# A change to a kernel

A Trainium2 kernel in raw Bass. Each change is traced through the code before it is run; then its result is given, and at the end why.

## The inputs

From the reference program:

~~~python
kernel_name = 'mk_adaln_ffn_d1_seqx_r2_b56b73'
~~~

The reference program's inputs, by name, type and shape:

~~~text
x: float32 [16, 512, 512]
fside_Bx1x1024x16_0: float32 [16, 1, 512, 16]
cond_1024: float32 [16, 512]
L0_cond_W: float32 [512, 512]
L0_cond_fc_bias: float32 [512]
L0_ffn_w_router: float32 [512, 16]
L0_ffn_b_router: float32 [16]
L0_ffn_w1: float32 [2048, 512]
L0_ffn_b1: float32 [2048]
L0_ffn_w2: float32 [512, 2048]
L0_ffn_b2: float32 [512]
~~~

## The kernel

This version passes the check below. Parts that the changes do not touch are left out, as marked.

~~~python
from contextlib import ExitStack
import concourse.bass as bass
from concourse import mybir
P = 128
NB = 16
NTOK = 512
D = 512
NE = 16
KC = D // P
TOPK = 4
ROWS = NB * NTOK
TILE = 512
FULL = (ROWS * TOPK - NE * (TILE - 1) + TILE - 1) // TILE
HALF = TILE // 2
HALVES = (ROWS * TOPK - FULL * TILE + NE * (HALF - 1)) // HALF
NTILE = FULL + (HALVES + 1) // 2
SLOTS = 4 * NB
LAG = 30
RING = 12
LRING = RING * TILE
LREG = LRING + TILE // 2
W = D + 16
RANK = 16
SUM = 256
NSUM = ROWS // SUM
ZP = 6 * RANK
ZB = ZP + 2
WARM = 48
PRE = 46
SPARE = 40
MORE = 36, 39, 43, 55
FOUR = 42
EARLY = 12
AHEAD = EARLY + 8
PACED = SLOTS + 13
PRESPLIT = [*range(8), *range(12, NE), *range(8, 12)]
ALU = mybir.AluOpType
ACT = mybir.ActivationFunctionType
AX = mybir.AxisListType
F32 = mybir.dt.float32
F32R = mybir.dt.float32r
BF16 = mybir.dt.bfloat16
I32 = mybir.dt.int32
LOWRANK_SCALE = 1.0 / (512 * 16)
HI, LO = 0, 1
def unlocked_by(j):
    return (j + 19) // 4 - 1 if j < FULL else NB
def chunks(j):
    return 2 if j == NTILE - 1 and HALVES % 2 == 1 else 4
def experts(j):
    return 1 if j < FULL else chunks(j) // 2
def x_buffer(s):
    return s if s < 4 else s % 2
def x_in(s):
    return 16 if s < 4 else 16 * ((s - 4) // 2 + 2)
def row_buffer(b):
    return b % 3 if b < 6 else b % 2
def rows_sent(b):
    return 64 * sum(row_buffer(i) == row_buffer(b) for i in range(b + 1))
def rows_before(b):
    return max((i for i in range(b) if row_buffer(i) == row_buffer(b)), default=None)
def result_buffers():
    used, at = [], {}
    for j in range(NTILE):
        free = [0, 1] + [2] * (j <= SPARE) + [3] * (j >= MORE[0])
        free += [4] * (MORE[1] <= j < MORE[3]) + [5] * (MORE[2] <= j < MORE[3])
        used.append(min(free, key=lambda k: (at.get(k, -1), k)))
        at[used[-1]] = j
    return used
RESULT_BUFFER = result_buffers()
def result_buffer(j):
    return RESULT_BUFFER[j]
def presplit_in(s):
    n = 2 * (s - SLOTS - 3)
    if s > SLOTS + 8:
        n -= 4
    return range(n, n + 2) if SLOTS + 3 <= s < SLOTS + 13 and s not in (SLOTS + 9, SLOTS + 10) else ()
def results_sent(j):
    return 16 * sum(chunks(i) for i in range(j + 1) if result_buffer(i) == result_buffer(j))
def results_before(j):
    return max((i for i in range(j) if result_buffer(i) == result_buffer(j)), default=None)
def turn_counts():
    batch, tile, n, taken, bank = {}, {}, 0, [], []
    for s in range(LAG + NTILE):
        if 1 <= s <= SLOTS:
            batch[s - 1] = n
            taken.append(None)
            bank.append(n % 2)
            n += 1
        if 0 <= s - LAG + 1 < NTILE:
            for c in range(chunks(s - LAG + 1)):
                tile[s - LAG + 1, c] = n
                taken.append(len(tile))
                bank.append(n % 2 if s <= SLOTS else (len(tile) - 1) % 3)
                n += 1
    return batch, tile, taken, bank, last_users(bank)
def last_users(bank):
    return [max((m for m in range(n) if bank[m] == bank[n]), default=None) for n in range(len(bank))]
def result_banks():
    count = 4 * NTILE - 4 + chunks(NTILE - 1)
    first = 4 * (SLOTS - LAG)
    bank = [n % 2 if n < first else (n - first + 2) % 3 if n < 4 * FOUR else n % 4 for n in range(count)]
    return bank, last_users(bank)
TURN_BATCH, TURN_TILE, TAKEN, TURN_BANK, TURN_USER = turn_counts()
RESULT_BANK, RESULT_USER = result_banks()
def rows_in(j):
    return sum(16 * (experts(i) + 1) for i in range(j % 2, j + 1, 2))
def per_half(j):
    return sum(experts(i) for i in range(j + 1))
def adaln_ffn(nc, xT, xrow, fvT, fuT, cond, fc, wT, wrT, br, w1T, b1T, w2T, b2R, outT):
    with ExitStack() as ctx:
        def sb(name, shape, dt):
            return ctx.enter_context(nc.sbuf_tensor(name, shape, dt))
        def sem(name):
            return ctx.enter_context(nc.semaphore(name))
        xg = nc.dram_tensor("xg", (LREG * NE, W), F32, kind="Internal").ap()
        yt = nc.dram_tensor("yt", (ROWS * TOPK, D), F32, kind="Internal").ap()
        table = nc.dram_tensor("table", (P, 8), I32, kind="Internal").ap()
        gbd = nc.dram_tensor("gbd", (NB, D), F32, kind="Internal").ap()
        w1f = sb("w1f", [P, NE, D], F32)
        w2f = sb("w2f", [P, NE, D], F32)
        w1c = sb("w1c", [P, 2, D], F32R)
        w2c = sb("w2c", [P, 2, D], F32R)
        w2l_at = nc.sbuf_base
        w2l = sb("w2l", [P, NE, D], F32R)
        yspare = nc.alloc_sbuf_tensor_at("yspare", [P, 4, D], F32, offset=w2l_at + 8 * D * 4)
        xs = sb("xs", [P, 2, KC, 2, NTOK], F32R)
# ... lines 128 to 152 left out
        top = sb("top", [P, 4, 8], F32)
        rep = sb("rep", [P, 4, NE + 4], F32)
        keep = sb("keep", [P, 4, NE], BF16)
        msum = sb("msum", [P, NE], F32)
# ... lines 157 to 178 left out
        lay = [ctx.enter_context(nc.psum_tensor(f"lay{c}", [P, 512], F32)) for c in range(2)]
        trn = [ctx.enter_context(nc.psum_tensor(f"trn{c}", [P, 512], F32)) for c in range(2)]
        hid = ctx.enter_context(nc.psum_tensor("hid", [P, 512], F32))
        rps = ctx.enter_context(nc.psum_tensor("rps", [P, 512], F32))
        yps = [ctx.enter_context(nc.psum_tensor(f"yps{c}", [P, 512], F32)) for c in range(2)]
# ... lines 184 to 195 left out
        gs = stx[:, 2:4, :].rearrange("p n d -> p (n d)").rearrange("p (k t) -> p k t", k=KC)
        wls = w2l[:, 0:8, :].rearrange("p (k h) d -> p k h d", h=2)
        uw = w2l[0:ZB, 12, :]
        zs = w2l[0:ZB, 13, :]
        vw = w2l[:, 14, 0:KC * 6 * RANK].rearrange("p (k a h r) -> p k a h r", k=KC, a=3, h=2)
        w2h = xs[:, :, :, :, :].rearrange("p n k h t -> p (n k h) t")
        w1x = (w1c, w2c)
# ... lines 203 to 208 left out
        yin = ([w2h[:, 8 * m:8 * m + 8, :].bitcast(F32) for m in range(2)]
               + [w2l[:, 8 * m:8 * m + 8, :].bitcast(F32) for m in range(2)])
        xin = ([w2f[:, 2 * m:2 * m + 2, :] for m in range(8)]
               + [grow[:, n, 2 * m:2 * m + 2, 0:D] for n in range(2) for m in range(2)]
# ... lines 213 to 225 left out
        s_gr = [sem(f"s_gr_{n}") for n in range(2)]
        g_z, g_id, g_up, g_tok, g_k, g_s, g_pace = (
            sem(n) for n in ("g_z", "g_id", "g_up", "g_tok", "g_k", "g_s", "g_pace"))
        p_z, p_w, p_r, p_lt, p_rk, p_cnt, p_pos, p_tn, p_f1, p_y = (
            sem(n) for n in ("p_z", "p_w", "p_r", "p_lt", "p_rk", "p_cnt", "p_pos", "p_tn", "p_f1", "p_y"))
        a_wh, a_xh, a_v, a_u, a_z, a_gel, a_exp, a_tn, a_hv, a_hh, a_w1, a_w2, a_p2, a_one, a_y = (
            sem(n) for n in ("a_wh", "a_xh", "a_v", "a_u", "a_z", "a_gel", "a_exp", "a_tn", "a_hv", "a_hh",
                             "a_w1", "a_w2", "a_p2", "a_one", "a_y"))
# ... lines 234 to 236 left out
        v_sv, v_macc, v_ix, v_ta, v_tb, v_hl, v_w1, v_w2, v_p2, v_y, v_one, v_cnt, v_sum = (
            sem(n) for n in ("v_sv", "v_macc", "v_ix", "v_ta", "v_tb", "v_hl", "v_w1", "v_w2", "v_p2", "v_y", "v_one", "v_cnt", "v_sum"))
        block = ctx.enter_context(nc.Block())
        @block.sync
        def _(sp):
            def load_x(s):
                if s >= 4:
                    sp.wait_ge(v_xl, s - 3 if s < 6 else s - 1)
                sp.dma_start(stx[:, x_buffer(s), :], xT[s]).then_inc(s_x[x_buffer(s)], 16)
            def load_v(b):
                if b > 0:
                    sp.wait_ge(v_v, b)
                sp.dma_start(fv[:, :, :], fvT[b]).then_inc(s_fv, 16)
            def load_u(b):
                if b > 0:
                    sp.wait_ge(v_u, b)
                if b > 1:
                    sp.wait_ge(p_lt, b - 1)
                sp.dma_start(fu[0:ZP, :], fuT[b]).then_inc(s_fu, 16)
                sp.dma_start(fu[ZP:ZB, :], gbd[b:b + 1, :].broadcast_to([2, D])).then_inc(s_fu, 16)
# ... lines 257 to 274 left out
            def store_tiles(n):
                sp.wait_ge(v_tb, n + 1)
                if n == 0:
                    sp.wait_ge(s_t0, 16)
                else:
                    sp.wait_ge(s_tb, 16 * n)
                sp.reg_load(r_tab, tbase[0:1, 0:1])
                at = sp.snap(r_tab, min_val=0, max_val=P - NE)
                sp.dma_start(table[bass.DynSlice(at, NE), :], tval[:, :, :].rearrange("e h f -> e (h f)")).then_inc(s_tb, 16)
            def load_tile(j):
                b = unlocked_by(j)
                if j >= FULL:
                    sp.wait_ge(s_th, 32)
                    b = NB - 1
                else:
                    sp.wait_ge(s_tb, 16 * (b + 1))
                n, size = (experts(j), HALF) if j >= FULL else (1, TILE)
                at = []
                for h in range(n):
                    sp.reg_load(r[2 * (j % 2) + h], table[j:j + 1, 4 * h + 1:4 * h + 2])
                    at.append(sp.snap(r[2 * (j % 2) + h], min_val=0, max_val=LREG * NE - size))
                for i in range(b + 1):
                    if i + 3 > b or i == 5:
                        for q in range(4):
                            sp.wait_ge(s_sc[row_buffer(i)][q], rows_sent(i))
                if j >= FULL:
                    sp.wait_ge(s_pad, 16 * NE)
                if j < 2:
                    sp.wait_ge(v_wl, KC)
                else:
                    sp.wait_ge(p_tn, TURN_TILE[j - 2, 3] + 1)
                    sp.wait_ge(v_id, j - 1)
# ... lines 307 to 312 left out
            def load_sum(i):
                n = len(xin)
                if i >= n:
                    sp.wait_ge(v_sum, 2 * (i - n) + 2)
                sp.dma_start(xin[i % n], xrow[i * SUM:(i + 1) * SUM, :].rearrange(
                    "(p h) d -> p h d", p=P)).then_inc(s_xr[i % n], 16)
            def load_parts(i):
                sp.dma_start(yin[i % len(yin)], yt[i * SUM * TOPK:(i + 1) * SUM * TOPK, :].rearrange(
                    "(p r) d -> p r d", p=P)).then_inc(s_yin[i % len(yin)], 16)
            for s in range(LAG + NTILE):
                b, q = divmod(s, 4)
                j = s - LAG
                if s + 6 < SLOTS:
                    load_x(s + 6)
# ... lines 327 to 330 left out
                if 2 <= s < 2 + NE:
                    sp.dma_start(w1f[:, s - 2, :], w1T[s - 2]).then_inc(s_ws, 16)
                    sp.dma_start(w2f[:, s - 2, :], w2T[s - 2]).then_inc(s_ws, 16)
                if LAG <= s < LAG + 3 * NE and (s - LAG) % 3 == 0:
                    e = (s - LAG) // 3
                    sp.dma_start(xg[e * LREG:e * LREG + HALF, :],
                                 xrow.rearrange("r d -> (r d)")[0:HALF * W].rearrange("(r d) -> r d", d=W)
# ... lines 338 to 344 left out
                if s == SLOTS + 16:
                    sp.wait_ge(p_tn, TURN_BATCH[SLOTS - 1] + 1)
                    sp.wait_ge(v_ix, NB)
                    sp.wait_ge(v_p2, NE)
                    sp.wait_ge(v_w2, PRE)
                    sp.wait_ge(p_lt, NB)
                    sp.wait_ge(v_u, NB)
                    sp.dma_start(b2f[:, :], b2R).then_inc(s_b2, 16)
                if s == SLOTS + 16 + 8:
                    for n in (4, 5):
                        sp.wait_ge(s_y[n], results_sent(max(i for i in range(NTILE) if result_buffer(i) == n)))
                if SLOTS + 16 <= s < SLOTS + 16 + EARLY:
                    load_sum(s - SLOTS - 16)
            for n, j in enumerate((NTILE - 2, NTILE - 1)):
                sp.wait_ge(p_tn, TURN_TILE[j, chunks(j) - 1] + 1)
                sp.wait_ge(v_id, j + 1)
                for m in range(2):
                    load_sum(EARLY + 2 * n + m)
            sp.wait_ge(v_w1, per_half(NTILE - 1))
            for i in range(EARLY + 4, len(xin)):
                load_sum(i)
            sp.wait_ge(p_y, 4 * NTILE - 4 + chunks(NTILE - 1))
            for j in range(NTILE - 3, NTILE):
                sp.wait_ge(s_y[result_buffer(j)], results_sent(j))
            def load_last(h):
                sp.dma_start(yin[(NSUM - 1) % len(yin)][:, 4 * h:4 * h + 4, :],
                             yt[(NSUM - 1) * SUM * TOPK:NSUM * SUM * TOPK, :].rearrange(
                                 "(p r) d -> p r d", p=P)[:, 4 * h:4 * h + 4, :]).then_inc(s_last[h], 16)
            for i in range(len(yin)):
                load_parts(i)
            for i in range(NSUM - 1):
                sp.wait_ge(v_sum, 2 * i + 2)
                if i + len(yin) < NSUM - 1:
                    load_parts(i + len(yin))
                elif i + len(yin) == NSUM - 1:
                    for h in range(2):
                        load_last(h)
                sp.dma_start(outT[i * SUM:(i + 1) * SUM, :].rearrange("(p h) d -> p h d", p=P),
                             ys[:, i // 2 % 2, i % 2 * 2:i % 2 * 2 + 2, :]).then_inc(s_out[i % 4], 16)
                if i + len(xin) < NSUM:
                    load_sum(i + len(xin))
            i = NSUM - 1
            for h in range(2):
                sp.wait_ge(v_sum, 2 * i + 2 * h + 2)
                sp.dma_start(outT[i * SUM:(i + 1) * SUM, :].rearrange("(p h) d -> p h d", p=P)[:, h, :],
                             ys[:, i // 2 % 2, i % 2 * 2 + h, :]).then_inc(s_last[h], 16)
            for h in range(2):
                sp.wait_ge(s_last[h], 32)
            for n in range(4):
                sp.wait_ge(s_out[n], 16 * ((NSUM - 1 - n + 3) // 4))
        @block.gpsimd
        def _(pool):
            pool.memset(idf[:, :], 0.0).then_inc(g_z, 1)
            pool.memset(upper[:, :], 0.0).then_inc(g_z, 1)
            pool.memset(base[:, :], 0.0).then_inc(g_z, 1)
            pool.memset(tzero[:, :, 0:2], 0).then_inc(g_z, 1)
            pool.memset(tzero[:, :, 2:4], HALF).then_inc(g_z, 1)
            pool.wait_ge(g_z, 5)
            pool.affine_select(out=idf[:, :], in_=idf[:, :], compare_op=ALU.not_equal, fill=1.0, base=0,
                               pattern=[[-1, P]], channel_multiplier=1).then_inc(g_id, 1)
            pool.affine_select(out=upper[:, :], in_=upper[:, :], compare_op=ALU.is_ge, fill=1.0, base=0,
                               pattern=[[-1, P]], channel_multiplier=1).then_inc(g_up, 1)
            for p, each, first in ((0, LRING, 0), (32, HALF, HALF), (64, 0, 1)):
                pool.wait_ge(g_up, 1 + p // 32)
                pool.iota(base[p:p + 1, :], [[each, NE]], base=first, channel_multiplier=0,
                          allow_small_or_imprecise_dtypes=True).then_inc(g_up, 1)
            pool.wait_ge(g_up, 4)
            pool.iota(tokid[:, :], [[TOPK * P, SLOTS]], base=0, channel_multiplier=TOPK).then_inc(g_tok, 1)
            pool.iota(thr[:, :], [[TILE, NE]], base=TILE, channel_multiplier=0,
                      allow_small_or_imprecise_dtypes=True).then_inc(g_k, 1)
            pool.iota(ebase[:, :], [[0, 1]], base=HALF, channel_multiplier=LREG,
                      allow_small_or_imprecise_dtypes=True).then_inc(g_k, 1)
            pool.iota(place1[:, :], [[0, 1]], base=1, channel_multiplier=1,
                      allow_small_or_imprecise_dtypes=True).then_inc(g_k, 1)
            for values in (tval, hval):
                pool.iota(values[:, :, 0], [[0, 2]], base=0, channel_multiplier=1).then_inc(g_k, 1)
                pool.memset(values[:, :, 1:4], 0).then_inc(g_k, 1)
            pool.iota(twice[:, :], [[0, 1]], base=2 * 96, channel_multiplier=2,
                      allow_small_or_imprecise_dtypes=True).then_inc(g_k, 1)
            pool.iota(hoff[:, :], [[HALF, 2]], base=0, channel_multiplier=0,
                      allow_small_or_imprecise_dtypes=True).then_inc(g_k, 1)
            pool.iota(lim[:, :], [[LREG, NE]], base=LREG, channel_multiplier=0,
                      allow_small_or_imprecise_dtypes=True).then_inc(g_k, 1)
            pool.iota(order[:, :], [[1, 2]], base=0, channel_multiplier=2).then_inc(g_k, 1)
            pool.memset(sumk[:, :], 0.0).then_inc(g_s, 1)
            for k in range(KC):
                pool.wait_ge(g_s, k + 1)
                pool.affine_select(out=sumk[:, :], in_=sumk[:, :], compare_op=ALU.not_equal, fill=1.0, base=-2 * NE * k,
                                   pattern=[[-1, NE]], channel_multiplier=1).then_inc(g_s, 1)
            paced = [0]
            def stop():
                pool.memset(pace[:, :], 0.0).then_inc(g_pace, 1)
                paced[0] += 1
                pool.wait_ge(g_pace, paced[0])
            def place_rows(b, q):
                pool.wait_ge(v_ix, b + 1)
                j = 4 * (b - RING + 3) - 1
                if j >= 0:
                    pool.wait_ge(s_gr[j % 2], 32 * (j // 2 + 1))
                    pool.wait_ge(s_gr[1 - j % 2], 32 * ((j - 1) // 2 + 1))
                for k in range(TOPK):
                    pool.indirect_dma_start(
                        out=xg, out_offset=bass.IndirectOffsetOnAxis(ap=ix[:, row_buffer(b), q, k:k + 1], axis=0),
                        in_=grows[row_buffer(b)][:, q, :], in_offset=None).then_inc(s_sc[row_buffer(b)][q], 16)
            def place_halves():
                pool.wait_ge(v_tb, NB + 1)
                pool.wait_ge(s_tb, 16 * NB)
                for h in range(2):
                    pool.indirect_dma_start(out=table.rearrange("r (h f) -> (r h) f", h=2),
                                            out_offset=bass.IndirectOffsetOnAxis(ap=thalf[:, h:h + 1], axis=0),
                                            in_=hval[:, h, :], in_offset=None).then_inc(s_th, 16)
            def send(j, c):
                if c % 2 == 0:
                    pool.wait_ge(a_y, 2 * j + c // 2 + 1)
                else:
                    pool.wait_ge(v_y, 2 * j + c // 2 + 1)
                pool.indirect_dma_start(
                    out=yt, out_offset=bass.IndirectOffsetOnAxis(ap=ids[:, j % 8, c:c + 1], axis=0),
                    in_=yss[result_buffer(j)][:, c, :], in_offset=None, bounds_check=ROWS * TOPK - 1,
                    oob_is_err=False).then_inc(s_y[result_buffer(j)], 16)
                if j + LAG + 2 >= PACED and c == 1:
                    stop()
            for s in range(LAG + NTILE + 2):
                b, q = divmod(s, 4)
                j = s - LAG - 2
                first = s <= LAG + 2 or SLOTS + 3 <= s
                if 0 <= s - 7 < SLOTS and first:
                    place_rows((s - 7) // 4, (s - 7) % 4)
                if 0 <= j < NTILE:
                    for c in range(chunks(j)):
                        send(j, c)
                if 0 <= s - 7 < SLOTS and not first:
                    place_rows((s - 7) // 4, (s - 7) % 4)
                if s == 4 * (NB + 1) + 4:
                    place_halves()
        @block.scalar
        def _(act):
            r = [act.alloc_register(f"r_act{n}") for n in range(6)]
            def split_w(k):
                act.wait_ge(s_w[k], 16)
                act.activation(wls[:, k, HI, :], wst[:, k, :], ACT.Copy).then_inc(a_wh, 1)
            def split_x(s):
                b, q = divmod(s, 4)
                act.wait_ge(s_x[x_buffer(s)], x_in(s))
                if b >= 2:
                    act.wait_ge(p_w, 4 * (b - 1))
                act.activation(xs[:, b % 2, :, HI, q * P:(q + 1) * P],
                               stx[:, x_buffer(s), :].rearrange("p (k t) -> p k t", k=KC), ACT.Copy).then_inc(a_xh, 1)
            def split_v(b):
                act.wait_ge(s_fv, 16 * (b + 1))
                if b > 0:
                    act.wait_ge(p_z, b)
                act.activation(vw[:, :, :, HI, :], fv[:, :, :].unsqueeze(2).broadcast_to([P, KC, 3, RANK]),
                               ACT.Copy).then_inc(a_v, 1)
            def split_u(b):
                act.wait_ge(s_fu, 32 * (b + 1))
                if b > 0:
                    act.wait_ge(p_w, 4 * b)
                act.activation(uw[:, :], fu[0:ZB, :], ACT.Copy).then_inc(a_u, 1)
            def split_z(b):
                act.wait_ge(p_z, b + 1)
                if b > 0:
                    act.wait_ge(p_w, 4 * b)
                act.activation(zs[0:ZP, :], hid[0:ZP, :], ACT.Copy, scale=LOWRANK_SCALE).then_inc(a_z, 1)
            def gelu(s):
                b, q = divmod(s, 4)
                if rows_before(b) is not None:
                    act.wait_ge(s_sc[row_buffer(b)][q], rows_sent(rows_before(b)))
                act.wait_ge(p_w, s + 1)
                act.activation(grows[row_buffer(b)][:, q, 0:D], lay[s % 2][:, :], ACT.Gelu).then_inc(a_gel, 1)
            def take_batch(s):
                n, h = TURN_BATCH[s], s % 2
                act.wait_ge(p_tn, n + 1)
                if s >= 2:
                    act.wait_ge(p_r, s // 2)
                else:
                    act.wait_ge(v_xl, 4)
                act.activation(gs[:, :, h * P:(h + 1) * P], turned[TURN_BANK[n]][:, :].rearrange("p (k t) -> p k t", k=KC),
                               ACT.Copy).then_inc(a_tn, 1)
            def take_tile(j, c):
                n = TURN_TILE[j, c]
                act.wait_ge(p_tn, n + 1)
                if j > 0:
                    act.wait_ge(p_f1, j)
                act.activation(gsb[:, :, HI, c * P:(c + 1) * P],
                               turned[TURN_BANK[n]][:, :].rearrange("p (k t) -> p k t", k=KC), ACT.Copy).then_inc(a_tn, 1)
            def split_w1(j, h):
                if j == 0:
                    act.wait_ge(s_ws, 32 * NE)
                act.wait_ge(s_gr[j % 2], rows_in(j))
                if j > 0:
                    act.wait_ge(p_f1, j)
                if h == 1:
                    act.wait_ge(p_y, 4 * PRE)
                act.reg_load(r[2 * (j % 3) + h], tabi[0:1, j % 2, h, 0:1])
                e = act.snap(r[2 * (j % 3) + h], min_val=0, max_val=NE - 1)
                act.activation(w1x[h][:, HI, :], w1f[:, bass.DynSlice(e, 1), :].rearrange("p a d -> p (a d)"),
                               ACT.Copy).then_inc(a_w1, 1)
                return e
            def presplit_w2(e):
                act.wait_ge(p_w, SLOTS)
                act.activation(w2h[:, e, :], w2f[:, e, :], ACT.Copy).then_inc(a_p2, 1)
            def hidden(j, e):
                act.wait_ge(p_f1, j + 1)
                if j > 0:
                    act.wait_ge(v_hl, j)
                n = TILE if j < FULL else HALF
                for h in range(len(e)):
                    act.activation(hv[:, h * n:(h + 1) * n], hid[:, h * n:(h + 1) * n], ACT.Relu,
                                   bias=b1c[:, bass.DynSlice(e[h], 1)]).then_inc(a_hv, 1)
            def split_hidden(j):
                act.wait_ge(a_hv, per_half(j))
                if j > 0:
                    act.wait_ge(p_y, 4 * j)
                n = chunks(j) * P
                act.activation(hh[:, 0:n], hv[:, 0:n], ACT.Copy).then_inc(a_hh, 1)
            def split_w2(j, e):
                if j > 0:
                    act.wait_ge(p_y, 4 * j)
                act.activation(w2c[:, HI, :], w2f[:, bass.DynSlice(e, 1), :].rearrange("p a d -> p (a d)"),
                               ACT.Copy).then_inc(a_w2, 1)
            def result(j, c):
                n = 2 * j + c // 2
                act.wait_ge(p_y, 4 * j + c + 1)
                if results_before(j) is not None:
                    act.wait_ge(s_y[result_buffer(j)], results_sent(results_before(j)))
                elif result_buffer(j) == 3:
                    act.wait_ge(v_xl, SLOTS)
                    act.wait_ge(p_r, SLOTS // 2)
                elif result_buffer(j) > 3:
                    b = NB - 6 + result_buffer(j)
                    for q in range(4):
# ... lines 577 to 594 left out
            expert = {}
            for s in range(LAG + NTILE + 1):
                b, q = divmod(s, 4)
                j = s - LAG
                if q == 0 and 1 <= b < NB:
                    split_z(b)
# ... lines 601 to 606 left out
                for n in presplit_in(s):
                    presplit_w2(PRESPLIT[n])
                if s == KC + 1 or q == 2 and 2 <= b <= NB:
                    if b == 1:
                        act.wait_ge(v_c, 3)
# ... lines 612 to 645 left out
        def _(dve):
            chain = [0]
            def step(ins):
                chain[0] += 1
                ins.then_inc(v_k, 1)
                dve.wait_ge(v_k, chain[0])
            def four(make):
                for q in range(4):
                    chain[0] += 1
                    make(q).then_inc(v_k, 1)
                dve.wait_ge(v_k, chain[0])
            r = [dve.alloc_register(f"r_dve{n}") for n in range(6)]
            def split_w(k):
                dve.wait_ge(a_wh, k + 1)
                dve.tensor_tensor(wls[:, k, LO, :], wst[:, k, :], wls[:, k, HI, :].bitcast(F32),
                                  ALU.subtract).then_inc(v_wl, 1)
            def split_x(s):
                b, q = divmod(s, 4)
                cols = slice(q * P, (q + 1) * P)
                dve.wait_ge(a_xh, s + 1)
                dve.tensor_tensor(xs[:, b % 2, :, LO, cols], stx[:, x_buffer(s), :].rearrange("p (k t) -> p k t", k=KC),
                                  xs[:, b % 2, :, HI, cols].bitcast(F32), ALU.subtract).then_inc(v_xl, 1)
            def split_v(b):
                dve.wait_ge(a_v, b + 1)
                dve.tensor_tensor(vw[:, :, :, LO, :], fv[:, :, :].unsqueeze(2).broadcast_to([P, KC, 3, RANK]),
                                  vw[:, :, :, HI, :].bitcast(F32), ALU.subtract).then_inc(v_v, 1)
            def split_u(b):
                dve.wait_ge(a_u, b + 1)
                dve.tensor_tensor(uw[64:ZB - 1, :], fu[64:ZB - 1, :], uw[64:ZB - 1, :].bitcast(F32),
                                  ALU.subtract).then_inc(v_u, 1)
            def split_z(b):
                dve.wait_ge(a_z, b + 1)
                dve.scalar_tensor_tensor(zs[32:64, :], hid[32:64, :], LOWRANK_SCALE, zs[32:64, :].bitcast(F32),
                                         ALU.mult, ALU.subtract).then_inc(v_z, 1)
            def take_tile(j, c):
                n = TURN_TILE[j, c]
                dve.wait_ge(a_tn, n + 1)
                dve.tensor_tensor(gsb[:, :, LO, c * P:(c + 1) * P],
                                  turned[TURN_BANK[n]][:, :].rearrange("p (k t) -> p k t", k=KC),
                                  gsb[:, :, HI, c * P:(c + 1) * P].bitcast(F32), ALU.subtract).then_inc(v_tn, 1)
# ... lines 686 to 704 left out
            def logits(b):
                dve.wait_ge(p_r, 2 * b + 2)
                if b > 0:
                    dve.wait_ge(p_lt, b)
                dve.tensor_scalar(lgT, rps[:, :], brc[:, 0:1], None, ALU.add).then_inc(v_lg, 1)
            def choose(b):
                lgs = rps[:, 256:256 + 4 * NE].rearrange("p (q e) -> p q e", q=4)
                dve.wait_ge(p_lt, b + 1)
                step(dve.tensor_reduce(lmax[:, :], lgs, AX.X, ALU.max))
                dve.tensor_tensor(lsub[:, :, :], lgs, lmax[:, :].unsqueeze(2).broadcast_to([P, 4, NE]),
                                  ALU.subtract).then_inc(v_sub, 1)
            def choose_rest(b):
# ... lines 717 to 722 left out
                step(dve.memset(top[:, :, TOPK:8], -1.0))
                four(lambda q: dve.match_replace(rep[:, q, :], top[:, q, :], prob[:, q, :], -2.0))
                if b > 0:
                    dve.wait_ge(p_rk, b)
                dve.tensor_scalar(keep[:, :, :], rep[:, :, 0:NE], -1.5, None, ALU.is_lt).then_inc(v_keep, 1)
                dve.wait_ge(v_keep, b + 1)
                dve.tensor_reduce(msum[:, :], keep[:, :, :].rearrange("p q e -> p e q"), AX.X,
# ... lines 730 to 748 left out
                step(dve.tensor_copy(growis[row_buffer(b)][:, :, D], tokid[:, 4 * b:4 * b + 4]))
                step(dve.tensor_scalar(growis[row_buffer(b)][:, :, D + 1:D + 4], stop8[:, :, 0:TOPK - 1], -1.0, None, ALU.add))
                dve.tensor_scalar(ix[:, row_buffer(b), :, :], stop8[:, :, 0:TOPK], -1.0, None, ALU.add).then_inc(v_ix, 1)
            def lot(*made):
                for ins in made:
                    chain[0] += 1
                    ins.then_inc(v_k, 1)
                dve.wait_ge(v_k, chain[0])
            def full_tiles(b):
                if b == 0:
                    dve.wait_ge(g_k, 11)
                lot(dve.tensor_scalar(pick, foldw[:, :], float(TILE), float(TILE), ALU.mult, ALU.add),
                    dve.tensor_scalar(roww, foldw[:, :], RING - 0.5, -float(LRING), ALU.is_gt, ALU.mult),
                    dve.memset(scan[0][:, 0:NE], 0.0), dve.memset(scan[1][:, 0:NE], 0.0))
                dve.wait_ge(p_cnt, b + 1)
                if b == NB - 1:
                    step(dve.tensor_copy(cnt[:, :], rps[0:NE, 464:465]))
                dve.tensor_tensor(neww, rps[0:NE, 448:464], pick, ALU.is_ge).then_inc(v_cnt, 1)
                dve.wait_ge(v_cnt, b + 1)
                lot(dve.tensor_copy(scan[0][:, NE:2 * NE], neww),
                    dve.scalar_tensor_tensor(roww, foldw[:, :], float(TILE), roww, ALU.mult, ALU.add))
                for n in range(4):
                    d = 1 << n
                    step(dve.tensor_tensor(scan[1 - n % 2][:, NE:2 * NE], scan[n % 2][:, NE:2 * NE],
                                           scan[n % 2][:, NE - d:2 * NE - d], ALU.add))
                lot(dve.tensor_tensor(keyw, scan[0][:, NE:2 * NE], neww, ALU.mult),
                    dve.scalar_tensor_tensor(roww, thr[:, :], float(LREG) / TILE, roww, ALU.mult, ALU.add))
            def tile_rows(n):
                if n > 0:
                    dve.wait_ge(s_tb, 16 * n)
                step(dve.scalar_tensor_tensor(pick, keyw, place1[:, 0:1], thr[:, :], ALU.is_equal, ALU.mult))
                step(dve.tensor_reduce(tdif[:, :], pick, AX.X, ALU.add))
                lot(dve.scalar_tensor_tensor(pick, keyw, place1[:, 0:1], roww, ALU.is_equal, ALU.mult),
                    dve.tensor_scalar(tskip[:, :], tdif[:, :], 0.5, None, ALU.is_gt),
                    dve.tensor_reduce(fnew[:, :], foldw[:, :], AX.X, ALU.add))
                lot(dve.tensor_reduce(tover[:, :], pick, AX.X, ALU.add),
                    dve.scalar_tensor_tensor(tdif[:, :], tdif[:, :], 1.0 / TILE, tskip[:, :], ALU.mult, ALU.subtract),
                    dve.tensor_copy(tbase[:, :], fnew[:, :]),
                    dve.tensor_tensor(foldw[:, :], foldw[:, :], neww, ALU.add))
                step(dve.scalar_tensor_tensor(tover[:, :], tskip[:, :], float(HALF - LREG), tover[:, :], ALU.mult, ALU.add))
                lot(dve.tensor_copy(tval[:, :, 0], tdif[:, 0:1].broadcast_to([NE, 2])),
                    dve.scalar_tensor_tensor(tval[:, :, 1], hoff[:, :], tskip[:, 0:1],
                                             tover[:, 0:1].broadcast_to([NE, 2]), ALU.mult, ALU.add),
                    dve.tensor_scalar(tval[:, :, 2], tskip[:, 0:1].broadcast_to([NE, 2]), -float(HALF), float(HALF),
                                      ALU.mult, ALU.add))
                dve.tensor_scalar(tval[:, :, 3], tover[:, 0:1].broadcast_to([NE, 2]), float(TILE - 1), None,
                                  ALU.add).then_inc(v_tb, 1)
                dve.wait_ge(v_tb, n + 1)
            def partial_tiles():
                step(dve.tensor_scalar(cmp[:, :], thr[:, :], cnt[:, 0:1], None, ALU.is_le))
                step(dve.tensor_reduce(fold[:, :], cmp[:, :], AX.X, ALU.add))
                step(dve.scalar_tensor_tensor(cnt[:, :], fold[:, :], -float(TILE), cnt[:, :], ALU.mult, ALU.add))
                step(dve.tensor_scalar(isnew[:, :], cnt[:, :], 0.5, None, ALU.is_gt))
                step(dve.tensor_scalar(tsec[:, :], cnt[:, :], HALF + 0.5, None, ALU.is_gt))
                step(dve.tensor_tensor(tnum[:, :], isnew[:, :], tsec[:, :], ALU.add))
                step(dve.tensor_scalar(tpair[:, 0:1], fold[:, :], 2.0, None, ALU.mult))
                dve.tensor_copy(tpair[:, 1:2], tnum[:, :]).then_inc(v_ta, 1)
            def list_ends():
                step(dve.tensor_scalar(tover[:, :], fold[:, :], RING - 0.5, -float(LRING), ALU.is_gt, ALU.mult))
                step(dve.scalar_tensor_tensor(tover[:, :], fold[:, :], float(TILE), tover[:, :], ALU.mult, ALU.add))
                step(dve.tensor_tensor(tover[:, :], tover[:, :], ebase[:, :], ALU.add))
            def half_rows():
                dve.wait_ge(p_pos, 1)
                list_ends()
                step(dve.tensor_tensor(tdif[:, :], rps[0:NE, 465:466], twice[:, :], ALU.subtract))
                step(dve.scalar_tensor_tensor(thalf[:, 0:1], tdif[:, :], isnew[:, 0:1], twice[:, :], ALU.mult, ALU.add))
                step(dve.scalar_tensor_tensor(tdif[:, :], tdif[:, :], tsec[:, 0:1], twice[:, :], ALU.mult, ALU.add))
                step(dve.tensor_scalar(thalf[:, 1:2], tdif[:, :], 1.0, None, ALU.add))
                step(dve.scalar_tensor_tensor(tskip[:, :], tnum[:, :], float(HALF), cnt[:, :], ALU.mult, ALU.subtract))
                step(dve.tensor_copy(hval[:, 0, 2:3], tskip[:, :]))
                step(dve.tensor_tensor(tskip[:, :], tover[:, :], tskip[:, :], ALU.subtract))
                step(dve.tensor_tensor(tover[:, :], tover[:, :], cnt[:, :], ALU.add))
                step(dve.tensor_copy(hval[:, 0, 1:2], tskip[:, :]))
                step(dve.tensor_scalar(hval[:, 0, 3:4], tskip[:, :], float(HALF - 1), None, ALU.add))
                step(dve.tensor_scalar(hval[:, 1, 1:2], tover[:, :], -float(HALF), None, ALU.add))
                dve.tensor_scalar(hval[:, 1, 3:4], tover[:, :], -1.0, None, ALU.add).then_inc(v_tb, 1)
            def split_w1(j, h):
                if j == 0:
                    dve.wait_ge(s_ws, 32 * NE)
                dve.wait_ge(s_gr[j % 2], rows_in(j))
                dve.reg_load(r[2 * (j % 3) + h], tabi[0:1, j % 2, h, 0:1])
                e = dve.snap(r[2 * (j % 3) + h], min_val=0, max_val=NE - 1)
                dve.wait_ge(a_w1, per_half(j - 1) + h + 1)
                dve.tensor_tensor(w1x[h][:, LO, :], w1f[:, bass.DynSlice(e, 1), :].rearrange("p a d -> p (a d)"),
                                  w1x[h][:, HI, :].bitcast(F32), ALU.subtract).then_inc(v_w1, 1)
                return e
            def presplit_w2(n):
                e = PRESPLIT[n]
                dve.wait_ge(p_w, SLOTS)
                dve.wait_ge(a_p2, n + 1)
                if e == 8:
                    dve.wait_ge(s_y[2], results_sent(max(j for j in range(NTILE) if result_buffer(j) == 2)))
                dve.tensor_tensor(w2l[:, e, :], w2f[:, e, :], w2h[:, e, :].bitcast(F32), ALU.subtract).then_inc(v_p2, 1)
            def split_w2(j, e):
                dve.wait_ge(a_w2, j + 1)
                dve.tensor_tensor(w2c[:, LO, :], w2f[:, bass.DynSlice(e, 1), :].rearrange("p a d -> p (a d)"),
                                  w2c[:, HI, :].bitcast(F32), ALU.subtract).then_inc(v_w2, 1)
            def hidden(j):
                dve.wait_ge(a_hh, j + 1)
                n = chunks(j) * P
                dve.tensor_tensor(hl[:, 0:n], hv[:, 0:n], hh[:, 0:n].bitcast(F32), ALU.subtract).then_inc(v_hl, 1)
            def result(j, c):
                dve.wait_ge(p_y, 4 * j + c + 1)
                if results_before(j) is not None:
                    dve.wait_ge(s_y[result_buffer(j)], results_sent(results_before(j)))
                elif result_buffer(j) == 3:
                    dve.wait_ge(a_xh, SLOTS)
                    dve.wait_ge(p_r, SLOTS // 2)
                elif result_buffer(j) > 3:
                    b = NB - 6 + result_buffer(j)
                    for q in range(4):
                        dve.wait_ge(s_sc[row_buffer(b)][q], rows_sent(b))
                if j == 1 or (j == 0 and c == 3):
                    for q in range(4):
                        dve.wait_ge(s_sc[2][q], rows_sent(5))
                dve.tensor_copy(yss[result_buffer(j)][:, c, :], second_out[RESULT_BANK[4 * j + c]][:, :]).then_inc(v_y, 1)
            def with_bias(i):
                dve.wait_ge(s_xr[i % len(xin)], 16 * (i // len(xin) + 1))
                x = xin[i % len(xin)]
                chain[0] += 1
                dve.tensor_tensor(x, x, b2f[:, :].unsqueeze(1).broadcast_to([P, 2, D]), ALU.add).then_inc(v_k, 1)
            def total(i):
                x, y = xin[i % len(xin)], yin[i % len(yin)]
                dve.wait_ge(s_yin[i % len(yin)], 16 * (i // len(yin) + 1))
                if i > 0:
                    dve.wait_ge(v_sum, 2 * i)
                for h in range(2):
                    chain[0] += 1
                    dve.tensor_tensor(two[:, 2 * h:2 * h + 2, :], y[:, 4 * h:4 * h + 2, :], y[:, 4 * h + 2:4 * h + 4, :],
                                      ALU.add).then_inc(v_k, 1)
                dve.wait_ge(v_k, chain[0])
                dve.tensor_tensor(x, x, two[:, 0:4:2, :], ALU.add).then_inc(v_sum, 1)
                dve.wait_ge(v_sum, 2 * i + 1)
                if i >= 4:
                    dve.wait_ge(s_out[i % 4], 16 * (i // 4))
                dve.tensor_tensor(ys[:, i // 2 % 2, i % 2 * 2:i % 2 * 2 + 2, :], x, two[:, 1:4:2, :],
                                  ALU.add).then_inc(v_sum, 1)
            def total_last(h):
                i = NSUM - 1
                x, y, pair = xin[i % len(xin)][:, h, :], yin[i % len(yin)], two[:, 2 * h:2 * h + 2, :]
                dve.wait_ge(s_last[h], 16)
                dve.wait_ge(v_sum, 2 * i + 2 * h)
                step(dve.tensor_tensor(pair, y[:, 4 * h:4 * h + 2, :], y[:, 4 * h + 2:4 * h + 4, :], ALU.add))
                dve.tensor_tensor(x, x, pair[:, 0, :], ALU.add).then_inc(v_sum, 1)
                dve.wait_ge(v_sum, 2 * i + 2 * h + 1)
                if h == 0:
                    dve.wait_ge(s_out[i % 4], 16 * (i // 4))
                dve.tensor_tensor(ys[:, i // 2 % 2, i % 2 * 2 + h, :], x, pair[:, 1, :], ALU.add).then_inc(v_sum, 1)
            dve.memset(brc[:, :], 0.0).then_inc(v_c, 1)
            dve.memset(wrz[:, :, :], 0.0).then_inc(v_c, 1)
            dve.memset(ones[:, :], 1.0).then_inc(v_c, 1)
            dve.memset(macc[:, :], 0.0).then_inc(v_c, 1)
            dve.memset(foldw[:, :], 0.0).then_inc(v_c, 1)
            dve.memset(grow[:, :, :, D:W], 0.0).then_inc(v_c, 1)
            dve.memset(grows[2][:, :, D:W], 0.0).then_inc(v_c, 1)
            dve.memset(hv[ZP:P, :], 1.0).then_inc(v_one, 1)
            step(dve.memset(prob[:, :, :], -1.0))
            dve.wait_ge(s_c, 32)
            dve.tensor_tensor(gb, gb, fcr, ALU.add).then_inc(v_gb, 1)
            split_v(0)
            for s in range(4):
                split_x(s)
            for k in range(KC):
                split_w(k)
            split_z(0)
            split_u(0)
            expert = {}
            for s in range(LAG + NTILE + 1):
                b, q = divmod(s, 4)
                j = s - LAG
                if q == 0 and 1 <= b < NB:
                    split_z(b)
                if s == KC + 1 or q == 2 and 2 <= b <= NB:
                    choose(b - 1)
                if s + 4 < SLOTS:
                    split_x(s + 4)
                if q == 1 and b + 1 < NB:
                    split_v(b + 1)
                if s == 1:
                    dve.wait_ge(s_br, 48)
                if 0 <= j - 1 < PRE:
# ... lines 930 to 932 left out
                if 0 <= j + 1 < NTILE and j != 0:
                    take_ids(j + 1)
                if s == KC + 1 or q == 2 and 2 <= b <= NB:
                    choose_rest(b - 1)
                    if s == KC + 1:
# ... lines 938 to 948 left out
                if s == 4 * (NB + 1) + 3:
                    half_rows()
                if s == KC or q == 1 and 2 <= b <= NB:
                    logits(b - 1)
                if j == 0:
# ... lines 954 to 991 left out
        def _(pe):
            def lowrank_in(b):
                pe.wait_ge(v_v, b + 1)
                j = 4 * b - LAG
                if j > 0:
                    pe.wait_ge(a_hv, j)
# ... lines 998 to 1021 left out
            def wait_taken(n):
                n = TURN_USER[n]
                if n is not None and TAKEN[n] is None:
                    pe.wait_ge(a_tn, n + 1)
                elif n is not None:
                    pe.wait_ge(v_tn, TAKEN[n])
            def turn_batch(s):
                b, q = divmod(s, 4)
                n = TURN_BATCH[s]
                pe.wait_ge(a_gel, s + 1)
                wait_taken(n)
                for k in range(KC):
                    last = pe.transpose(turned[TURN_BANK[n]][:, k * P:(k + 1) * P], grows[row_buffer(b)][:, q, k * P:(k + 1) * P],
                                        idf[:, :])
                last.then_inc(p_tn, 1)
# ... lines 1037 to 1049 left out
            def turn_logits(b):
                pe.wait_ge(v_lg, b + 1)
                pe.wait_ge(g_s, KC + 1)
                for q in range(4):
                    last = pe.matmul(rps[:, 256 + q * NE:256 + (q + 1) * NE], lgT[:, q * P:(q + 1) * P], sumk[:, :],
                                     start=True, stop=True)
                last.then_inc(p_lt, 1)
# ... lines 1057 to 1069 left out
            def counts(b):
                pe.wait_ge(v_macc, b + 1)
                last = pe.matmul(rps[0:NE, 448:464], ones[:, 0:NE], macc[:, :], start=True, stop=True)
                if b == NB - 1:
                    last = pe.matmul(rps[0:NE, 464:465], macc[:, :], ones[:, 0:1], start=True, stop=True)
                last.then_inc(p_cnt, 1)
            def positions():
                pe.wait_ge(v_ta, 1)
                pe.matmul(rps[0:NE, 465:466], ones[0:NE, 0:NE], tpair[:, 0:1], start=True, stop=False)
                pe.matmul(rps[0:NE, 465:466], upper[0:NE, 0:NE], tpair[:, 1:2], start=False,
                          stop=True).then_inc(p_pos, 1)
# ... lines 1081 to 1098 left out
            def ffn1(j):
                pe.wait_ge(a_tn, TURN_TILE[j, chunks(j) - 1] + 1)
                if j > 0:
                    pe.wait_ge(a_hv, per_half(j - 1))
                pe.wait_ge(v_z, min((j + LAG) // 4 + 1, NB))
                n = TILE if j < FULL else HALF
                parts = [slice(h * n, (h + 1) * n) for h in range(experts(j))]
                for h, cols in enumerate(parts):
# ... lines 1107 to 1117 left out
            def second(j, c):
                if j < PRE:
                    return w2c[:, HI, :], w2c[:, LO, :]
                e = expert[j][c // 2 if j >= FULL else 0]
                return [w[:, bass.DynSlice(e, 1), :].rearrange("p a d -> p (a d)") for w in (w2h, w2l)]
            def ffn2(j, c):
                if c == 0:
                    pe.wait_ge(v_hl, j + 1)
                    if j < PRE:
                        pe.wait_ge(v_w2, j + 1)
                    else:
                        pe.wait_ge(v_p2, NE)
                n = 4 * j + c
# ... lines 1131 to 1135 left out
                if last_user is not None:
                    pe.wait_ge(a_y if last_user % 2 == 0 else v_y, last_user // 2 + 1)
                w = second(j, c)
                for i, (hx, a) in enumerate(((hh, HI), (hh, LO), (hl, HI))):
# ... lines 1140 to 1144 left out
            for _ in range(WARM):
                pe.matmul(yps[1][:, 0:P], ones[:, :], ones[:, :], start=True, stop=True)
            for s in range(LAG + NTILE + 1):
                b, q = divmod(s, 4)
                j = s - LAG
                if s < SLOTS:
                    if q == 0:
# ... lines 1152 to 1172 left out
                for c in range(4):
                    if 0 <= j + 1 < NTILE and c < chunks(j + 1):
                        turn_tile(j + 1, c)
                    if 0 <= j - 1 and c < chunks(j - 1) and (j != NTILE - 1 or c >= 2):
                        ffn2(j - 1, c)
                if s == 4 * NB + 3:
# ... lines 1179 to 1185 left out
def kernel(**inputs):
# ... lines 1187 to 1191 left out
    def lay(v):
        return _np.ascontiguousarray(v)
# ... lines 1194 to 1210 left out
    args = [nc.dram_tensor(n, v.shape, _mybir.dt.from_np(v.dtype), kind="ExternalInput").ap()
            for n, v in arrays.items()]
    args.append(nc.dram_tensor("outT", (8192, 512), _mybir.dt.float32, kind="ExternalOutput").ap())
# ... lines 1214 to 1217 left out
~~~

## The check

Each version is built for the chip and then run in the instruction-level simulator with its race detector on. The run must end, and the outputs must be finite and agree with the reference within bounds. A version can fail by a data race, a semaphore race, a deadlock, NaN or inf, wrong values, a read of memory that it has not written, or a refusal by the build. The simulator fills memory that was never written with NaN and refuses most reads of bytes that still belong to an earlier tile.

## Change 1, to the kernel above

~~~diff
--- before.py
+++ after.py
@@ -836,7 +836,7 @@
                 e = PRESPLIT[n]
                 dve.wait_ge(p_w, SLOTS)
                 dve.wait_ge(a_p2, n + 1)
-                if e == 8:
+                if e == 99:
                     dve.wait_ge(s_y[2], results_sent(max(j for j in range(NTILE) if result_buffer(j) == 2)))
                 dve.tensor_tensor(w2l[:, e, :], w2f[:, e, :], w2h[:, e, :].bitcast(F32), ALU.subtract).then_inc(v_p2, 1)
             def split_w2(j, e):
~~~

### Trace

1. The diff has one hunk. In the DVE `presplit_w2(n)`, `if e == 8:` becomes `if e == 99:`. The guarded line is a wait on `s_y[2]`. The instruction after it writes `w2l[:, e, :]` and increments `v_p2`. No shape, bank or increment changes.

2. Is the branch dead now? `e = PRESPLIT[n]` takes values 0 to 15 only, so 99 never occurs and the wait is gone. `PRESPLIT` is 0..7, 12..15, 8..11, so e = 8 is n = 12.

3. What shares those bytes? `yspare = nc.alloc_sbuf_tensor_at("yspare", [P, 4, D], F32, offset=w2l_at + 8 * D * 4)` starts at row 8 of `w2l`. Its four rows are therefore `w2l[:, 8:12, :]`. The definition of `yss` is left out. Buffers 3 and above take other waits in `result` (the x/router waits, the `s_sc` waits), and the removed guard names `s_y[2]`, so `yss[2]` is `yspare`.

4. Last use of buffer 2. FULL = (32768 - 8176 + 511)//512 = 49, HALVES = 11760//256 = 45, NTILE = 72. Tiles 0..35 cycle 0,1,2, so tile 35 takes 2. Tile 36 takes 3 (new), 37 takes 0, 38 takes 1, 39 takes 4 (new). At tile 40 the last uses are 0:37, 1:38, 2:35, 3:36, 4:39, so it takes 2. From tile 41 buffer 2 is not offered. The last reader of `yspare` is `send(40, c)`, four indirect DMAs that increment `s_y[2]`.

5. When does DVE overwrite it? `presplit_in(s)` gives n = 0..11 for s = 67..72 and nothing at 73 and 74. It gives 12,13 at s = 75 and 14,15 at s = 76. PE, ACT and DVE tile index j = s - 30 is 45 at s = 75. Pool reaches `send(40, ...)` at its own s = 72, but loop numbers on different engines order nothing.

6. Do the remaining waits close it? `dve.wait_ge(p_w, SLOTS)` concerns batch matmuls. `dve.wait_ge(a_p2, n + 1)` follows ACT, whose `presplit_w2` waits only for `p_w`. Neither follows a send of tile 40. The writers of `yspare` for tile 40 are a separate question: DVE's copies raise `v_y` and ACT's raise `a_y`, which PE waits for before reusing result banks. The read by the DMA is what lacks a partner.

7. Do DVE's `result` waits cover it indirectly? Continuing the allocation: 41 takes 3, 42 takes 0, 43 takes 5, 44 takes 1 (previous 38), 45 takes 4 (previous 39), 46 takes 3 (previous 41). By s = 75 DVE has handled results up to about tile 44, whose reuse wait is for tile 38; tile 45 would add only 39. Even an argument from order on the Pool queue, that a later send's completion shows the earlier read finished, would need a wait for tile 41 or later. The first is tile 46's result, after these writes. No `s_y[2]` wait occurs in `result` after tile 40.

8. Does the `ids` ring cover it? `send` reads `ids[:, j % 8, c:c + 1]`. `take_ids` is left out, but the slot reused by `take_ids(46)` at s = 75 was used by tile 38, and 47's by tile 39. Tile 40's slot returns only at `take_ids(48)`, called at s = 77. Reuse protection of that ring alone does not reach tile 40 in time. A stronger hidden wait cannot be excluded.

9. Do Pool's other signals help? `stop()` starts at j + 32 >= 77 and waits only for its own memset; DVE is not shown waiting for `g_pace`. The last `place_rows` comes at s = 70, before `send(38)`. `place_halves` at s = 72 follows `send(40)`, yet its `s_th` is awaited by sync only for tiles >= 49, later than tile 46's data. So none of these supplies an edge.

10. Is there another conflict? Rows 9, 10, 11 (n = 13..15) depended on the same guard through DVE program order, so all four rows lose it. The later sync wait covers `s_y[4]` and `s_y[5]` only. Semaphore counts stay reachable, because removing a wait cannot create a deadlock here.

11. Weighing: the DMA reads of `yspare` for tile 40 and DVE's writes of `w2l[:, 8:12, :]` touch the same bytes with nothing printed ordering them. With about three steps of slack the data may often come out right, but a race detector should report the pair. Wrong values would only follow if the send really lagged. The forecast is a data race; the remaining doubt lies in the hidden part of `take_ids` and the loop body.

Verdict before the run: it fails with a data race (chance of passing: 9 in 100).

### Result

The version failed with a data race.

~~~text
RaceCondition: Single-core race (core 0)
WRITE(w2l) without proper synchronization with prior op READ(yspare_49) that updates s_y_2 to 784, but this WRITE only waited on s_y_2 >= 768. The prior op is SDMA packets on SWDGE queue 0 (qPoolDynamic) engines 0,1,2,3,4,5,6,7,8,9,10,11,12,13,14,15 (#416 on engine 0).
Prior Instruction I-4439 :  PL DMACopy out=[dt.float32@yt_set:[[512, 32768], [1, 512]]] in=[dt.float32@yspare_49_set:[[2048, 128], [1, 512]], dt.int32@ids_set:[[32, 128], [1, 1]], R[Pool_val_32767_4437]] queue=qPoolDynamic mode=Copy oob_is_err=False cce_op=AluOpType.bypass single_packet=False ant_dge_precooked=False  update:S[s_y_2]+=16
Current Instruction I-12927 : DVE TensorTensor wait:S[a_p2]>=13 out=[dt.float32r@w2l_set+4096:[[8192, 128], [1, 512]]] in=[dt.float32@w2f_set+4096:[[8192, 128], [1, 512]], dt.float32@xs_set+4096:[[8192, 128], [1, 512]]] op=AluOpType.subtract  update:S[v_p2]++1
~~~

## Trying a fix

Step 11 found this pair. `yspare_49` is tile 40's source: its first send raises `s_y_2` from 768 to 784; all four reach 832. The write is e = 8, behind `a_p2` 13. ACT's e = 8 presplit can wait for 832, keeping DVE's removed wait out.

~~~diff
--- before.py
+++ after.py
@@ -544,4 +544,6 @@
             def presplit_w2(e):
                 act.wait_ge(p_w, SLOTS)
+                if e == 8:
+                    act.wait_ge(s_y[2], results_sent(max(j for j in range(NTILE) if result_buffer(j) == 2)))
                 act.activation(w2h[:, e, :], w2f[:, e, :], ACT.Copy).then_inc(a_p2, 1)
             def hidden(j, e):
~~~

ACT's thirteenth presplit now follows all thirteen uses of buffer 2, and DVE's writes to rows 8 to 11 wait for `a_p2` 13 to 16, so the order carries over. The new wait stands at s = 75, after both engines have likely issued tile 40's results, and Pool needs nothing later to send them. A deadlock looks unlikely; the main doubt is a hidden conflict in left-out lines. Chance of passing: 93 in 100.

The patched version passed the check.

The run confirms that ACT's wait for 832 reaches DVE's writes through `a_p2`; the patched version was not run on a chip. The patch cures the fault and keeps the direct wait out of DVE. It gives up some overlap: ACT's own write goes to `w2h`, yet it and all later ACT work now follow tile 40's sends. A wait in DVE's `presplit_w2`, just before its e = 8 write, would also do.

## Why change 1 failed

The full semaphore increment alone shows that a DMA has finished, as the Trainium skill's DMA page states. Before the change, `if e == 8:` made DVE wait for that full count ahead of all four overlaid rows. The skill's architecture overview calls unsynchronised access to the same memory a real hazard, so a chip could send weight residuals instead of results into `yt` if the DMA lagged (not run).

The trace in hindsight. The forecast was right. Steps 3 to 7 decided it, and they hold: the overlay, tile 40 as the last user, n = 12 at s = 75, and no wait on `s_y[2]` beyond the one for tile 35. Step 10 leaves out the final sync loop over the last three tiles' buffers, which changes nothing, since buffer 2 is not offered after tile 40.

Step 3 inferred `yss[2]` from left-out lines, and steps 8 and 11 left `take_ids` open. The message settles both: it pairs the spare tensor with buffer 2's semaphore, and the report itself shows that no hidden wait orders the pair.

To carry over. When a wait before a write into an overlaid buffer is removed or made unreachable, find the last DMA that reads the overlay and compare its final semaphore count with the highest count that the writing engine has still waited for, directly or through another engine's semaphore. A wait on another signal also serves if that signal is itself ordered after the DMA's reads.
